# A change to a kernel

A Trainium2 kernel in raw Bass. Each change is traced through the code before it is run; then its result is given, and at the end why.

## The inputs

The reference program's inputs, by name, type and shape:

~~~text
x: float32 [4, 512, 128]
ctx_1024: float32 [4, 77, 128]
mask_BxS2_bf1: bool [4, 77]
L0_xattn_Wq: float32 [128, 128]
L0_xattn_bq: float32 [128]
L0_xattn_Wk: float32 [128, 128]
L0_xattn_bk: float32 [128]
L0_xattn_Wv: float32 [128, 128]
L0_xattn_bv: float32 [128]
L0_xattn_Wo: float32 [128, 128]
L0_xattn_bo: float32 [128]
L0_ffn_in_proj_w: float32 [384, 128]
L0_ffn_in_proj_b: float32 [384]
L0_ffn_out_proj_w: float32 [128, 128]
L0_ffn_out_proj_b: float32 [128]
L0_ffn_ln1_g: float32 [128]
L0_ffn_ln1_b: float32 [128]
L0_ffn_ln2_g: float32 [128]
L0_ffn_ln2_b: float32 [128]
L0_ffn_wg: float32 [128, 8]
L0_ffn_w1: float32 [8, 128, 512]
L0_ffn_b1: float32 [8, 512]
L0_ffn_w2: float32 [8, 512, 128]
L0_ffn_b2: float32 [8, 128]
L1_xattn_Wq: float32 [128, 128]
L1_xattn_Wk: float32 [128, 128]
L1_ffn_W_r: float32 [128, 128]
L1_ffn_W_k: float32 [128, 128]
L1_ffn_W_v: float32 [128, 128]
L1_ffn_mu_r: float32 [128]
L1_ffn_mu_k: float32 [128]
~~~

## The kernel

This version passes the check below. Parts that the changes do not touch are left out, as marked.

~~~python
from contextlib import ExitStack
import concourse.bass as bass
from concourse import mybir
P = 128
B, SEQ, D = 4, 512, 128
NJ = SEQ // P
NT = B * NJ
KEYS = 77
H, HD = 16, 8
G = 4
HG = H // G
GW = HG * KEYS
# ... lines 13 to 19 stand in the diff
E, FF = 8, 512
FC = FF // P
# ... lines 22 to 26 left out
GONE = -3.0e38
# ... lines 28 to 30 left out
U8 = mybir.dt.uint8
# ... lines 32 to 39 stand in the diff
    at, out = 0, {}
    for name, width in widths.items():
        out[name] = ap[:, at:at + width]
        at += width
    return out
def fill_parts():
    import numpy as np
    rest = np.float32(MASK_FILL / SCALE)
    out = []
    for _ in range(3):
        top = (rest.view(np.uint32) & np.uint32(0xFFFF0000)).view(np.float32)
# ... lines 51 to 57 stand in the diff
        def pb(name, shape, dt=F32):
            return stack.enter_context(nc.psum_tensor(name, shape, dt))
        def sem(name):
            return stack.enter_context(nc.semaphore(name))
# ... lines 62 to 74 stand in the diff
        x1 = sb("x1", [P, NT, D])
# ... lines 76 to 95 stand in the diff
            mv[n] = sb(f"mv_{n}", [P, B, 2])
# ... lines 97 to 101 left out
        mx0 = sb("mx0", [P, H])
        d0 = sb("d0", [P, H, KEYS])
        e0 = sb("e0", [P, SW])
        pT = sb("pT", [P, NCH, P])
        rden = sb("rden", [P, H])
        at0 = sb("at0", [P, D])
# ... lines 108 to 131 left out
        w1T = area_a[:, 0:FC * E * D].rearrange("p (c e n) -> p c e n", c=FC, e=E)
        w2 = area_b[:, 0:FC * E * D].rearrange("p (c e n) -> p c e n", c=FC, e=E)
        seen_early = sb("seen_early", [P, EARLY, E])
        b1T = sb("b1T", [P, FC, E])
        b1z = sb("b1z", [P, FC, E * E])
        b2 = sb("b2", [E, D])
        w12 = sb("w12", [P, E, D])
        b12 = sb("b12", [E, D])
        omu = sb("omu", [P, 2])
        wr_now = sb("wr_now", [P, D])
        wr_prev = sb("wr_prev", [P, D])
        wk_now = sb("wk_now", [P, D])
        wk_prev = sb("wk_prev", [P, D])
        cur = sb("cur", [P, D + E])
# ... lines 146 to 152 stand in the diff
        lsq = sb("lsq", [P, 3])
        lvar = sb("lvar", [P, 3])
        lrs = sb("lrs", [P, 3])
        lnm = sb("lnm", [P, 3])
# ... lines 157 to 163 stand in the diff
        mxc = sb("mxc", [P, 2, H])
        dif = d0
        cut = area_b[:, 1 * SW:2 * SW].rearrange("p (h k) -> p h k", h=H)
        ex1 = area_b[:, 2 * SW:3 * SW].rearrange("p (h k) -> p h k", h=H)
        p1 = e0
        pT1 = pT
        rden1 = sb("rden1", [P, H])
        att1 = sb("att1", [P, D])
        x3 = sb("x3", [P, 2, D])
# ... lines 173 to 178 left out
        psS = pb("psS", [P, G, 512])
# ... lines 180 to 188 stand in the diff
        gates_set w12_made w12_stored b1_spread b12_made b12_stored cur_set kcur_set c_turned c_copied
# ... lines 190 to 195 left out
        def hold(e, semaphore, value, alone=False):
            if isinstance(value, int):
                if value > 0:
                    e.wait_ge(semaphore, value)
                return
            if not alone:
                e.wait_ge(s["constants_set"], 1)
            e.wait_ge(semaphore, value)
            if alone:
                e.sem_inc(s["passed"], 1)
# ... lines 206 to 222 stand in the diff
            e.wait_ge(s["stored"], 16 * NT)
        @block.gpsimd
        def _(e):
            e.memset(ones[:], 1.0).then_inc(s["constants_set"], 1)
            e.memset(expo[:], -0.5).then_inc(s["constants_set"], 1)
# ... lines 228 to 244 stand in the diff
                e.tensor_tensor(rstd[k][:], veps[k][:], expo[:], ALU.pow).then_inc(s[k + "_rstd"], 1)
# ... lines 246 to 256 stand in the diff
                    hold(e, s["m_res"], j)
                    e.tensor_tensor(zob[:], zt[:], Rw["ob"][:, None, :].broadcast_to([P, B, D]), ALU.add).then_inc(s["zob_made"], 1)
                def xbias():
                    hold(e, s["q_z"], B * j + B, alone=True)
                    for b in range(B):
                        e.tensor_tensor(x1[:, NJ * b + j], x1[:, NJ * b + j], Rw["b2"], ALU.add).then_inc(s["x1_biased"], 1)
# ... lines 263 to 272 left out
                steps = dict(zrstd=lambda: rstd_of("m", 2 * j), zbias=zbias, xbias=xbias, yrstd=lambda: rstd_of("m", 2 * j + 1),
                             yaffine=affine, ystore=store)
# ... lines 275 to 328 left out
            def mix(t, par):
# ... lines 330 to 332 left out
                def end():
                    hold(e, s["f_one"], t + 1)
                    hold(e, s["f_vv"], t + 1)
                    e.tensor_tensor(vv, vv, er, ALU.mult).then_inc(s["f_mul"], 1)
                    hold(e, s["f_mul"], t + 1)
                    hold(e, s["stored"], 16 * t)
                    e.tensor_tensor(fin[:], x3[:, par], vv, ALU.add).then_inc(s["f_fin"], 1)
                return dict(scale4=ln_scalars(2, t, s["n4_sq"], s["n4_step"], s["n4_nm"]), half=one, end=end)
            hand_over(e, among=among, experts=experts, query=query, weigh=weigh)
# ... lines 342 to 357 stand in the diff
                    hold(e, s["h_q"], j)
                    e.activation(xnT.rearrange("p b n -> p (b n)"), psM0, ACT.Copy).then_inc(s["h_xnT"], 1)
                def queries():
                    hold(e, s["h_q"], j + 1)
                    hold(e, s["s_made"], B * j)
                    e.activation(q0T.rearrange("p b n -> p (b n)"), psM0, ACT.Identity, bias=Cl["bq"]).then_inc(s["h_qT"], 1)
# ... lines 364 to 394 left out
                    def f():
                        hold(e, s[ready], j + 1)
                        hold(e, s["lg_made"], j)
                        e.activation(mT.rearrange("p b n -> p (b n)"), psM1, ACT.Copy).then_inc(s[done], 1)
# ... lines 399 to 428 left out
                    def f():
                        if n == 0:
                            hold(e, s["mty"], t)
                        hold(e, s["mb_made"], 4 * t + n + 2)
                        if n == 0:
                            e.activation(mparts[:, E], psM0[:, 0:D], ACT.Copy)
                        lo, hi, at = [(0, 3, D), (3, 7, 0), (7, 8, 0)][n]
                        for x_ in range(lo, hi):
                            ins = e.activation(mparts[:, x_], psM0[:, at + (x_ - lo) * D:at + (x_ - lo + 1) * D], ACT.Copy,
                                               scale=cur[:, D + x_:D + x_ + 1])
                        ins.then_inc(s["mb_out"], 1)
# ... lines 440 to 475 left out
                    def f():
                        if g == 0:
                            hold(e, s["a_made"], t)
                        hold(e, s["p_turned"], 3 * t + g + 1)
                        if g < 2:
                            e.activation(pT1[:, 4 * g:4 * g + 4].rearrange("p c n -> p (c n)"), psT[:, 0], ACT.Copy)\
                                .then_inc(s["p_copied"], 1)
                        else:
                            e.activation(pT1[:, 8], psT[:, 0, 0:P], ACT.Copy)
                            e.activation(pT1[0:LAST, 9], psT[0:LAST, 0, P:2 * P], ACT.Copy).then_inc(s["p_copied"], 1)
                    return f
                return dict(exp=a, sign=b, copy0=c(0), copy1=c(1), copy2=c(2))
            def mix(t, par):
# ... lines 489 to 504 left out
                def value():
                    hold(e, s["f_v"], t + 1)
                    hold(e, s["f_fin"], t)
                    e.activation(vv, psT[:, 1, 3 * P:4 * P], ACT.Copy).then_inc(s["f_vv"], 1)
                return dict(sum4=a1, square4=a2, norm4=a3, shift=shift, acts=acts, fvalue=value)
            hand_over(e, among=among, experts=experts, query=query, kept=kept, weigh=weigh)
# ... lines 511 to 547 stand in the diff
                hold(e, s[k + "_stats"], B * n + B, alone=True)
# ... lines 549 to 551 left out
                e.tensor_scalar(veps[k][:], mv[k][:, :, 1], EPS, None, ALU.add).then_inc(s[k + "_veps"], 1)
            def normalise(k, dst, src, n, n_out):
                hold(e, s[k + "_rstd"], n + 1)
                for b in range(B):
# ... lines 556 to 561 stand in the diff
                    hold(e, s["h_turned"], j)
                    normalise("x", xn, lambda b: x1[:, NJ * b + j], j, s["h_xn"])
                def tile(b):
# ... lines 565 to 576 left out
                    def second():
                        hold(e, s["t_turned"], 3 * u + 2)
                        hold(e, s["pv_made"], u)
                        e.tensor_copy(pT[:, 4:8].rearrange("p c n -> p (c n)"), psT[:, 1]).then_inc(s["t_copiedV"], 1)
# ... lines 581 to 590 stand in the diff
                        hold(e, s["o_proj"], u + 1)
                        e.tensor_tensor(x1[:, t], psM0[:, 384:512], x1[:, t], ALU.add).then_inc(s["x1_made"], 1)
                    return {f"mx{b}": highest, f"sub{b}": subtract, f"cb{b}": second, f"nm{b}": norm, f"x{b}": add}
                steps = dict(hstats=hstats, hnorm=hnorm)
# ... lines 595 to 604 stand in the diff
                    hold(e, s["y_n"], B * j)
                    hold(e, s["x1_made"], B * j + B)
                    statistics("m", lambda b: x1[:, NJ * b + j], 2 * j)
                def znorm():
# ... lines 609 to 612 left out
                    def f():
                        hold(e, s["q_made"], B * j + b + 1)
                        if b == 0:
                            hold(e, s["m_pv"], B * j)
                        e.tensor_tensor(qkv[:, b], psM1[:, 0:3 * D], Rw["inb"], ALU.add).then_inc(s["q_stored"], 1)
                    return f
                def product(l):
                    def f():
                        hold(e, s["q_stored"], B * j + B)
                        hold(e, s["m_o"], B * j)
                        e.tensor_tensor(prod[:, l].rearrange("p (m n) -> p m n", m=B),
                                        qkv[:, l, None, 0:D].broadcast_to([P, B, D]),
                                        qkv[:, :, D:2 * D], ALU.mult).then_inc(s["m_prod"], 1)
                    return f
                def weighed(l):
                    def f():
                        hold(e, s["m_w"], j + 1)
                        hold(e, s["m_sc"], B * j + l + 1)
                        e.tensor_tensor(prod[:, l].rearrange("p (h d m) -> p h d m", h=MH, m=B),
                                        qkv[:, :, 2 * D:3 * D].rearrange("p m (h d) -> p h d m", h=MH),
                                        sc[:, l].rearrange("p m h -> p h m")[:, :, None, :].broadcast_to([P, MH, MHD, B]),
                                        ALU.mult).then_inc(s["m_pv"], 1)
                    return f
                def dot(l):
                    def f():
                        if l == 0:
                            hold(e, s["m_pv"], B * j)
                        hold(e, s["m_prod"], B * j + l + 1)
                        e.tensor_reduce(sc[:, l].rearrange("p m h -> p (m h)"), prod[:, l].rearrange("p (m d) -> p m d", d=MHD),
                                        AX, ALU.add).then_inc(s["m_sc"], 1)
# ... lines 643 to 656 left out
                    def f():
                        if l == 0:
                            hold(e, s["y_made"], j)
                        hold(e, s["m_pv"], B * j + l + 1)
                        e.tensor_reduce(oo[:, l], prod[:, l].rearrange("p (n m) -> p n m", m=B), AX, ALU.add).then_inc(s["m_o"], 1)
# ... lines 662 to 680 left out
                    e.tensor_tensor(gp[:], geq[:], C["prio"][:, None, :].broadcast_to([P, B, E]), ALU.mult).then_inc(s["g_step"], 1)
# ... lines 682 to 744 left out
                    def f():
                        for h in range(H):
                            if h % 4 == 0:
                                e.wait_ge(s["topk_step"], n[0] - 3 + h // 4)
                            ins = e.match_replace(left[:, h], top[:, r, h], (left if r else scores_sb[par])[:, h], GONE)
                            if h % 4 == 3:
                                ins.then_inc(s["topk_step"] if (r or h < H - 1) else s["topk_step"], 1)
                        n[0] += 4
# ... lines 753 to 771 left out
                return out_
# ... lines 773 to 782 stand in the diff
            run_tiles(e, topk=topk, value=value)
        @block.tensor
# ... lines 785 to 815 stand in the diff
                ins.then_inc(done, 1)
            def attend(j, par):
                def hturn():
# ... lines 819 to 821 left out
                def hq():
                    hold(e, s["h_xnT"], j + 1)
                    mm(psM0, Wt["wq0"], xnT.rearrange("p b n -> p (b n)"), start=True, stop=True).then_inc(s["h_q"], 1)
# ... lines 825 to 837 stand in the diff
                            if g == 0:
                                hold(e, s["s_exp"], u + 1)
                                hold(e, s["t_copiedA"], 3 * u)
                            elif g == 1:
                                hold(e, s["t_copiedV"], u)
                            else:
                                hold(e, s["t_copiedA"], 3 * u + 1)
                            for c in range(4 * g, min(4 * g + 4, NCH)):
                                w = P if c < NCH - 1 else LAST
                                ins = tr(psT[0:w, g % 2, (c % 4) * P:(c % 4 + 1) * P], e0[:, c * P:c * P + w], ident)
                            ins.then_inc(s["t_turned"], 1)
                        return f
                    def value():
# ... lines 851 to 859 stand in the diff
                        tr(psM0[:, 256:384], at0[:], ident).then_inc(s["o_turned"], 1)
                    def project():
                        hold(e, s["o_T"], u + 1)
                        mm(psM0[:, 384:512], at0T[:], Wt["wo0"], start=True, stop=True).then_inc(s["o_proj"], 1)
                    return {f"s{b}": scores, f"ta{b}": turn(0), f"tb{b}": turn(1), f"tc{b}": turn(2), f"v{b}": value,
                            f"ot{b}": oturn, f"op{b}": project}
                steps = dict(hturn=hturn, hq=hq)
# ... lines 867 to 891 stand in the diff
                    if isinstance(j, int) and j == 0:
# ... lines 893 to 897 left out
                    def f():
                        hold(e, s["q_zT"], j + 1)
                        hold(e, s["q_stored"], B * j + b)
                        mm(psM1[:, 0:3 * D], mT[:, b], Wt["inw"], start=True, stop=True).then_inc(s["q_made"], 1)
                    return f
                def mturn():
# ... lines 904 to 906 left out
                def proj():
                    hold(e, s["m_oT"], j + 1)
                    for b in range(B):
                        ins = mm(psM1[:, b * P:(b + 1) * P], mT[:, b], Wt["outw"], start=True, stop=True)
# ... lines 911 to 920 left out
                steps = dict(zturn=zturn, mturn=mturn, proj=proj, yturn=yturn, lg=logits)
# ... lines 922 to 925 left out
            def gates_of(early):
                def places():
                    bank, n, upto = (psM0, EARLY, seen_early) if early else (psM1, NT, seen_to[1])
# ... lines 929 to 935 left out
                    mm(bank[:, 0:n * E], ones[:], upto.rearrange("p t e -> p (t e)"), start=False, stop=True).then_inc(s["pos_made"], 1)
                return dict(places=places)
            e.wait_ge(s["w12_stored"], 2)
# ... lines 939 to 944 stand in the diff
                    hold(e, s["n2_out"], t)
                    tr(psM0[:, 0:P], cur[:, 0:D], ident)
                    tr(psM0[0:E, P:2 * P], cur[:, D:D + E], ident).then_inc(s["c_turned"], 1)
                def moe(n):
                    def f():
# ... lines 950 to 954 left out
                        else:
                            hold(e, s["mb_out"], 3 * t + n)
                            lo, hi = ((3, 7), (7, 8))[n - 1]
# ... lines 958 to 982 left out
            def weigh(t, par):
                def turn(g):
                    def f():
                        if g == 0:
                            hold(e, s["p_set"], t + 1)
                        hold(e, s["p_copied"], 3 * t + g)
                        for c in range(4 * g, min(4 * g + 4, NCH)):
                            w = P if c < NCH - 1 else LAST
                            ins = tr(psT[0:w, 0, (c % 4) * P:(c % 4 + 1) * P], p1[:, c * P:c * P + w], ident)
                        ins.then_inc(s["p_turned"], 1)
                    return f
                return dict(turn0=turn(0), turn1=turn(1), turn2=turn(2))
            def value(t, par):
                def times():
                    if isinstance(t, int) and t == 0:
                        e.wait_ge(s["gates_set"], 2)
                    hold(e, s["p_copied"], 3 * t + 3)
# ... lines 1000 to 1007 stand in the diff
                def turn():
# ... lines 1009 to 1011 left out
                    tr(psT[:, 1, 0:P], zf, ident).then_inc(s["f_turned"], 1)
                def up():
# ... lines 1014 to 1018 left out
                    mm(psT[:, 1, 2 * P:3 * P], prev, wr_prev[:], start=False, stop=True, skip_group_check=True).then_inc(s["f_kr"], 1)
                def down():
                    hold(e, s["f_sq"], t + 1)
                    mm(psT[:, 1, 3 * P:4 * P], ka, Wt["wv"], start=True, stop=True, skip_group_check=True).then_inc(s["f_v"], 1)
                return dict(fturn=turn, up=up, down=down)
# ... lines 1024 to 1035 stand in the diff
keep down norm3 max2 sum2 copy0 zturn square2 zT turn1 ask scale2 fvalue copy1 qT mark2 turn2 max3 end
scores norm2 ends affine copy2""".split()
# ... lines 1038 to 1054 left out
        steps = {}
# ... lines 1056 to 1071 left out
def hand_over(e, among, gates=None, **stages):
    steps = dict(among(NJ - 1, (NJ - 1) % 2))
# ... lines 1074 to 1087 left out
def kernel(**inputs):
    import numpy as np
    import concourse.bacc as bacc
# ... lines 1091 to 1111 stand in the diff
    rows = np.concatenate([a["L0_xattn_bo"], a["L0_ffn_in_proj_b"], a["L0_ffn_out_proj_b"], a["L0_ffn_ln1_g"],
# ... lines 1113 to 1121 stand in the diff
        w2=a["L0_ffn_w2"].reshape(E, FC, P, D).transpose(2, 1, 0, 3),
# ... lines 1123 to 1133 left out
~~~

## The check

Each version is built for the chip and then run in the instruction-level simulator with its race detector on. The run must end, and the outputs must be finite and agree with the reference within bounds. A version can fail by a data race, a semaphore race, a deadlock, NaN or inf, wrong values, a read of memory that it has not written, or a refusal by the build. The simulator fills memory that was never written with NaN and refuses most reads of bytes that still belong to an earlier tile.

## Change 1, to the kernel above

~~~diff
--- before.py
+++ after.py
@@ -13,7 +13,13 @@
 SW = H * KEYS
 NCH = -(-SW // P)
 LAST = SW - (NCH - 1) * P
-VW = D + H
+VC = 3
+VE = HD + 1
+VW = H * VE
+VB = VC * VE
+REP = 3 * KEYS
+FIRST = [min(c * P // KEYS, H - VC) for c in range(NCH)]
+SHIFT = [c * P % KEYS for c in range(NCH)]
 TOPK = 32
 EARLY = NJ - 1
 MH, MHD = 4, 32
@@ -32,8 +38,9 @@
 ALU = mybir.AluOpType
 ACT = mybir.ActivationFunctionType
 AX = mybir.AxisListType.X
-CONSTS = dict(ident=P, tri=P, blk=HG, prio=E, notfirst=NT, headmask=NCH * VW)
-WEIGHTS = dict(wk0=D, wv0=D, wq0=D, wo0=D, inw=3 * D, outw=D, wq1=D, wk1=D, wr=D, wk=D, wv=D, wg=E)
+CONSTS = dict(ident=P, tri=P, blk=HG, prio=E, notfirst=NT, vmask=NCH * VC * HD, dmask=NCH * VC)
+EARLY_W = dict(wk0=D, wk1=D, wv0=D, wq0=D, wo0=D)
+WEIGHTS = dict(inw=3 * D, outw=D, wq1=D, wr=D, wk=D, wv=D, wg=E)
 COLS = dict(bq=1, bk=1, bv=1, mur=1, muk=1)
 ROWS = dict(bo=D, inb=3 * D, ob=D, g1=D, b1=D, g2=D, b2=D)
 def parts(ap, widths):
@@ -51,7 +58,7 @@
         out.append(float(top))
         rest = np.float32(rest - top)
     return out
-def build(nc, x, ctxT, mask, consts_d, weights_d, cols_d, rows_d, b1T_d, b2_d, w1T_d, w2_d, out):
+def build(nc, x, ctxT, mask, consts_d, early_d, weights_d, cols_d, rows_d, vblk1_d, b1T_d, b2_d, w1T_d, w2_d, out):
     with ExitStack() as stack:
         def sb(name, shape, dt=F32):
             return stack.enter_context(nc.sbuf_tensor(name, shape, dt))
@@ -62,13 +69,14 @@
         consts = sb("consts", [P, sum(CONSTS.values())])
         C = parts(consts, CONSTS)
         weights = sb("weights", [P, sum(WEIGHTS.values())])
-        Wt = parts(weights, WEIGHTS)
+        early = sb("early", [P, sum(EARLY_W.values())])
+        Wt = parts(weights, WEIGHTS) | parts(early, EARLY_W)
         cols = sb("cols", [P, len(COLS)])
         Cl = parts(cols, COLS)
         rows = sb("rows", [P, sum(ROWS.values())])
         Rw = parts(rows, ROWS)
         ident, tri, blk = C["ident"], C["tri"], C["blk"]
-        headmask = C["headmask"].rearrange("p (c n) -> p c n", n=VW)
+        vmask = C["vmask"].rearrange("p (n d) -> p n d", d=HD)
         ones = sb("ones", [P, P])
         expo = sb("expo", [P, HG])
         tiny = sb("tiny", [P, 1])
@@ -76,20 +84,19 @@
         yg = sb("yg", [P, NT, D + E])
         hT = sb("hT", [P, 2, B, P])
         x2 = hT.rearrange("p n b c -> p (n b) c")
-        ctx_sb = sb("ctx_sb", [P, B, KEYS])
+        ctx_sb = sb("ctx_sb", [P, B, REP])
         area_a = sb("area_a", [P, 4 * SW])
-        area_b = sb("area_b", [P, B * NCH * P])
-        ctxrep = area_b.rearrange("p (b n) -> p b n", b=B)
+        area_b = sb("area_b", [P, FC * E * D])
         mask_u8 = sb("mask_u8", [P, B, KEYS], U8)
         mask_f = sb("mask_f", [P, B, KEYS])
-        mrow = sb("mrow", [65, B, HG, KEYS], BF16)
+        mrow = sb("mrow", [65, B, KEYS], BF16)
         mones = sb("mones", [65, P], BF16)
         k0 = sb("k0", [P, B, KEYS])
         k1 = sb("k1", [P, B, KEYS])
         kblk0 = sb("kblk0", [P, B, HG, KEYS])
         kblk1 = sb("kblk1", [P, B, HG, KEYS])
-        vblk0 = sb("vblk0", [P, B, NCH, VW])
-        vblk1 = sb("vblk1", [P, B, NCH, VW])
+        vblk0 = sb("vblk0", [P, B, NCH, VB])
+        vblk1 = sb("vblk1", [P, B, NCH, VB])
         stats, mv, veps, rstd = {}, {}, {}, {}
         for n in ("x", "m"):
             stats[n] = sb(f"stats_{n}", [P, B, 6])
@@ -146,7 +153,7 @@
         kcur = sb("kcur", [P, GW])
         y1T = sb("y1T", [P, P])
         gT = sb("gT", [E, P])
-        mparts = C["headmask"][:, 0:(E + 1) * D].rearrange("p (e n) -> p e n", n=D)
+        mparts = sb("mparts", [P, E + 1, D])
         junk = xn[:, 0:3]
         lsum = sb("lsum", [P, 3])
         lneg = sb("lneg", [P, 3])
@@ -157,7 +164,7 @@
         yn = Wt["wk0"]
         z2 = Wt["wv0"]
         z2T = Wt["wk1"]
-        q1T = C["headmask"][:, (E + 1) * D:(E + 2) * D]
+        q1T = Wt["wq0"]
         scores_sb = [area_a[:, n * SW:(n + 1) * SW].rearrange("p (h k) -> p h k", h=H) for n in range(2)]
         left = area_b[:, 0 * SW:1 * SW].rearrange("p (h k) -> p h k", h=H)
         top = sb("top", [P, TOPK // 8, H, 8])
@@ -180,9 +187,10 @@
         psT = pb("psT", [P, 2, 512])
         psM = pb("psM", [P, 2, 512])
         psM0, psM1 = psM[:, 0], psM[:, 1]
+        pv0, pv1 = (bank[:, 0:VW].rearrange("p (h n) -> p h n", n=VE) for bank in (psM0, psM1))
         scores_ps = psS[:, :, 0:GW].rearrange("p g (i k) -> p g i k", k=KEYS)
-        names = """x_in b_in ctx_in mask_in consts_in weights_in w1_in w2_in k0_made k1_made k0_copied k1_copied mask_cast
-        mrow_made k0_masked kblk0_made kblk1_made ctx_rep v_turned v_masked den_cols xbo_made h_xn h_turned
+        names = """x_in b_in ctx_in mask_in consts_in weights_in w1_in w2_in vblk1_in x_rest rows_in early_in k0_made k1_made k0_copied k1_copied mask_cast
+        mrow_made k0_masked kblk0_made kblk1_made v_turned v_masked den_cols xbo_made h_xn h_turned
         h_xnT h_q h_qT s_made s_max s_sub s_exp t_turned t_copiedA t_copiedV pv_made pv_den pv_norm o_turned
         o_T o_proj x1_made q_z q_turned q_zT q_made q_stored zob_made m_prod m_sc m_sub m_exp m_w m_pv m_o
         m_turned m_oT m_proj m_res y_n y_g y_made y_stored y_turned y_T lg_made g_d g_exp seen pos_made
@@ -206,17 +214,21 @@
         block = stack.enter_context(nc.Block())
         @block.sync
         def _(e):
-            e.dma_start(ctx_sb[:], ctxT).then_inc(s["ctx_in"], 16)
-            e.dma_start(weights[:], weights_d).then_inc(s["weights_in"], 16)
-            e.dma_start(cols[:], cols_d).then_inc(s["weights_in"], 16)
+            xt = x1.rearrange("p (b j) d -> p b j d", b=B)
+            xd = x.rearrange("p (b j) d -> p b j d", b=B)
+            e.dma_start(xt[:, :, 0], xd[:, :, 0]).then_inc(s["x_in"], 16)
+            e.dma_start(early[:], early_d).then_inc(s["early_in"], 16)
+            e.dma_start(cols[:], cols_d).then_inc(s["early_in"], 16)
             e.dma_start(mask_u8[:], mask.broadcast_to([P, B * KEYS]).rearrange("p (b k) -> p b k", b=B)).then_inc(s["mask_in"], 16)
-            e.dma_start(x1[:], x).then_inc(s["x_in"], 16)
-            e.dma_start(rows[:], rows_d.broadcast_to([P, sum(ROWS.values())])).then_inc(s["x_in"], 16)
+            e.dma_start(rows[:], rows_d.broadcast_to([P, sum(ROWS.values())])).then_inc(s["rows_in"], 16)
+            for j in range(1, NJ):
+                e.dma_start(xt[:, :, j], xd[:, :, j]).then_inc(s["x_rest"], 16)
             e.dma_start(b1T[:], b1T_d).then_inc(s["b_in"], 16)
             e.dma_start(b2[:], b2_d).then_inc(s["b_in"], 16)
+            e.dma_start(weights[:], weights_d).then_inc(s["weights_in"], 16)
             e.dma_start(w1T, w1T_d).then_inc(s["w1_in"], 16)
-            e.wait_ge(s["v_turned"], 2 * B * 3)
             e.dma_start(w2, w2_d).then_inc(s["w2_in"], 16)
+            e.dma_start(vblk1[:], vblk1_d).then_inc(s["vblk1_in"], 16)
             with e.Fori(0, NT) as t:
                 hold(e, s["f_fin"], t + 1)
                 e.dma_start(out[t], fin[:]).then_inc(s["stored"], 16)
@@ -228,17 +240,11 @@
             e.memset(tiny[:], TINY).then_inc(s["constants_set"], 1)
             e.memset(mones[:], 1.0).then_inc(s["constants_set"], 1)
             e.memset(mrow[:], 0.0).then_inc(s["constants_set"], 1)
-            e.memset(ctxrep[:, :, SW:], 0.0).then_inc(s["constants_set"], 1)
             e.memset(b1z[:], 0.0).then_inc(s["constants_set"], 1)
             e.memset(zfT[:], 0.0).then_inc(s["constants_set"], 1)
             e.wait_ge(s["consts_in"], 16)
-            for v in (vblk0, vblk1):
-                for b in range(B):
-                    e.tensor_copy(v[:, b, :, D:VW], headmask[:, :, D:VW]).then_inc(s["den_cols"], 1)
-            e.wait_ge(s["k1_copied"], 1)
-            for b in range(B):
-                e.tensor_tensor(kblk1[:, b], k1[:, b, None, :].broadcast_to([P, HG, KEYS]),
-                                blk[:, :, None].broadcast_to([P, HG, KEYS]), ALU.mult).then_inc(s["kblk1_made"], 1)
+            e.tensor_copy(vblk0.rearrange("p b c (i n) -> p b (c i) n", n=VE)[:, :, :, HD],
+                          C["dmask"][:, None, :].broadcast_to([P, B, NCH * VC])).then_inc(s["den_cols"], 1)
             e.wait_ge(s["constants_set"], 2)
             def rstd_of(k, n):
                 hold(e, s[k + "_veps"], n + 1)
@@ -246,11 +252,19 @@
             def attend(j, par):
                 def bias():
                     if isinstance(j, int) and j == 0:
-                        e.wait_ge(s["x_in"], 32)
+                        e.wait_ge(s["rows_in"], 16)
                     hold(e, s["h_xn"], B * j + B, alone=True)
                     for b in range(B):
                         e.tensor_tensor(x1[:, NJ * b + j], x1[:, NJ * b + j], Rw["bo"], ALU.add).then_inc(s["xbo_made"], 1)
-                return dict(hrstd=lambda: rstd_of("x", j), bias=bias)
+                steps = dict(hrstd=lambda: rstd_of("x", j), bias=bias)
+                if isinstance(j, int) and j == 0:
+                    def blocks():
+                        e.wait_ge(s["k1_copied"], 1)
+                        for b in range(B):
+                            e.tensor_tensor(kblk1[:, b], k1[:, b, None, :].broadcast_to([P, HG, KEYS]),
+                                            blk[:, :, None].broadcast_to([P, HG, KEYS]), ALU.mult).then_inc(s["kblk1_made"], 1)
+                    steps["kblk1"] = blocks
+                return steps
             def among(j, par):
                 def zbias():
                     hold(e, s["q_z"], B * j + B)
@@ -342,16 +356,13 @@
             run_tiles(e, experts=experts, query=query, weigh=weigh, value=value, mix=mix)
         @block.scalar
         def _(e):
+            e.dma_start(ctx_sb[:], ctxT).then_inc(s["ctx_in"], 16)
             e.dma_start(consts[:], consts_d).then_inc(s["consts_in"], 16)
-            e.wait_ge(s["weights_in"], 32)
+            e.wait_ge(s["early_in"], 32)
             e.wait_ge(s["k0_made"], 1)
             e.activation(k0.rearrange("p b k -> p (b k)"), psM0[:, 0:B * KEYS], ACT.Identity, bias=Cl["bk"]).then_inc(s["k0_copied"], 1)
             e.wait_ge(s["k1_made"], 1)
             e.activation(k1.rearrange("p b k -> p (b k)"), psM1[:, 0:B * KEYS], ACT.Copy).then_inc(s["k1_copied"], 1)
-            e.wait_ge(s["ctx_in"], 16)
-            for b in range(B):
-                e.activation(ctxrep[:, b, 0:SW].rearrange("p (h k) -> p h k", k=KEYS),
-                             ctx_sb[:, b, None, :].broadcast_to([P, H, KEYS]), ACT.Copy).then_inc(s["ctx_rep"], 1)
             def attend(j, par):
                 def turned():
                     hold(e, s["h_turned"], j + 1)
@@ -511,37 +522,6 @@
             run_tiles(e, experts=experts, query=query, kept=kept, weigh=weigh, mix=mix)
         @block.vector
         def _(e):
-            fills = fill_parts()
-            e.wait_ge(s["mask_in"], 16)
-            e.tensor_copy(mask_f[:], mask_u8[:]).then_inc(s["mask_cast"], 1)
-            e.wait_ge(s["mask_cast"], 1)
-            e.wait_ge(s["constants_set"], 5)
-            for n, f in enumerate(fills):
-                for i in range(HG):
-                    e.tensor_scalar(mrow[32 * n:32 * n + 1, :, i, :], mask_f[32 * n:32 * n + 1], -f, f, ALU.mult, ALU.add)\
-                        .then_inc(s["mrow_made"], 1)
-            e.wait_ge(s["k0_copied"], 1)
-            e.tensor_tensor(k0[:], k0[:], mask_f[:], ALU.mult).then_inc(s["k0_masked"], 1)
-            e.wait_ge(s["k0_masked"], 1)
-            e.wait_ge(s["consts_in"], 16)
-            for b in range(B):
-                e.tensor_tensor(kblk0[:, b], k0[:, b, None, :].broadcast_to([P, HG, KEYS]),
-                                blk[:, :, None].broadcast_to([P, HG, KEYS]), ALU.mult).then_inc(s["kblk0_made"], 1)
-            for n in range(2 * B * 3):
-                v, b, g = (vblk0, vblk1)[n // (3 * B)], n // 3 % B, n % 3
-                lo, hi = 4 * g, min(4 * g + 4, NCH)
-                e.wait_ge(s["v_turned"], n + 1)
-                e.tensor_tensor(v[:, b, lo:hi, 0:D], psT[:, n % 2, 0:(hi - lo) * P].rearrange("p (c n) -> p c n", n=P),
-                                headmask[:, lo:hi, 0:D], ALU.mult).then_inc(s["v_masked"], 1)
-            e.wait_ge(s["constants_set"], 7)
-            e.wait_ge(s["b_in"], 32)
-            e.tensor_copy(b1z[:, :, ::E + 1], b1T[:]).then_inc(s["b1_spread"], 1)
-            e.wait_ge(s["weights_in"], 32)
-            e.tensor_scalar(omu[:], cols[:, 3:5], -1.0, 1.0, ALU.mult, ALU.add).then_inc(s["b1_spread"], 1)
-            e.wait_ge(s["b1_spread"], 2)
-            for dst, w, c in ((wr_now, "wr", Cl["mur"]), (wr_prev, "wr", omu[:, 0:1]), (wk_now, "wk", Cl["muk"]), (wk_prev, "wk", omu[:, 1:2])):
-                e.tensor_scalar(dst[:], Wt[w], c, None, ALU.mult).then_inc(s["b1_spread"], 1)
-            e.wait_ge(s["x_in"], 32)
             def statistics(k, src, n):
                 for b in range(B):
                     e.bn_stats(stats[k][:, b], src(b)).then_inc(s[k + "_stats"], 1)
@@ -556,6 +536,8 @@
                     e.tensor_scalar(dst[:, b], src(b), mv[k][:, b, 0:1], rstd[k][:, b:b + 1], ALU.subtract, ALU.mult).then_inc(n_out, 1)
             def attend(j, par):
                 def hstats():
+                    if isinstance(j, int) and j == 0:
+                        e.wait_ge(s["x_in"], 16)
                     hold(e, s["h_xn"], B * j)
                     statistics("x", lambda b: x1[:, NJ * b + j], j)
                 def hnorm():
@@ -581,10 +563,10 @@
                     def norm():
                         hold(e, s["pv_made"], u + 1)
                         hold(e, s["pv_norm"], u)
-                        e.reciprocal(rden[:], psM0[:, D:VW]).then_inc(s["pv_den"], 1)
+                        e.reciprocal(rden[:], pv0[:, :, HD]).then_inc(s["pv_den"], 1)
                         hold(e, s["pv_den"], u + 1)
                         hold(e, s["o_turned"], u)
-                        e.tensor_tensor(at0.rearrange("p (h d) -> p h d", h=H), psM0[:, 0:D].rearrange("p (h d) -> p h d", h=H),
+                        e.tensor_tensor(at0.rearrange("p (h d) -> p h d", h=H), pv0[:, :, 0:HD],
                                         rden[:, :, None].broadcast_to([P, H, HD]), ALU.mult).then_inc(s["pv_norm"], 1)
                     def add():
                         hold(e, s["xbo_made"], B * j + B)
@@ -595,10 +577,45 @@
                 for b in range(B):
                     steps.update(tile(b))
                 if isinstance(j, int) and j == 0:
+                    def masks():
+                        e.wait_ge(s["mask_in"], 16)
+                        e.tensor_copy(mask_f[:], mask_u8[:]).then_inc(s["mask_cast"], 1)
+                        e.wait_ge(s["mask_cast"], 1)
+                        e.wait_ge(s["constants_set"], 5)
+                        for n, f in enumerate(fill_parts()):
+                            e.tensor_scalar(mrow[32 * n:32 * n + 1], mask_f[32 * n:32 * n + 1], -f, f, ALU.mult, ALU.add)\
+                                .then_inc(s["mrow_made"], 1)
+                    def blocks():
+                        e.wait_ge(s["k0_copied"], 1)
+                        e.tensor_tensor(k0[:], k0[:], mask_f[:], ALU.mult).then_inc(s["k0_masked"], 1)
+                        e.wait_ge(s["k0_masked"], 1)
+                        e.wait_ge(s["consts_in"], 16)
+                        for b in range(B):
+                            e.tensor_tensor(kblk0[:, b], k0[:, b, None, :].broadcast_to([P, HG, KEYS]),
+                                            blk[:, :, None].broadcast_to([P, HG, KEYS]), ALU.mult).then_inc(s["kblk0_made"], 1)
+                    def values(b):
+                        def f():
+                            e.wait_ge(s["v_turned"], b + 1)
+                            e.tensor_tensor(vblk0[:, b].rearrange("p c (i n) -> p (c i) n", n=VE)[:, :, 0:HD],
+                                            psM1[:, b % 2 * 256:b % 2 * 256 + NCH * VC * HD].rearrange("p (n d) -> p n d", d=HD),
+                                            vmask, ALU.mult).then_inc(s["v_masked"], 1)
+                        return f
+                    def mixed():
+                        e.wait_ge(s["constants_set"], 7)
+                        e.wait_ge(s["b_in"], 32)
+                        e.tensor_copy(b1z[:, :, ::E + 1], b1T[:]).then_inc(s["b1_spread"], 1)
+                        e.wait_ge(s["weights_in"], 16)
+                        e.wait_ge(s["early_in"], 32)
+                        e.tensor_scalar(omu[:], cols[:, 3:5], -1.0, 1.0, ALU.mult, ALU.add).then_inc(s["b1_spread"], 1)
+                        e.wait_ge(s["b1_spread"], 2)
+                        for dst, w, c in ((wr_now, "wr", Cl["mur"]), (wr_prev, "wr", omu[:, 0:1]), (wk_now, "wk", Cl["muk"]), (wk_prev, "wk", omu[:, 1:2])):
+                            e.tensor_scalar(dst[:], Wt[w], c, None, ALU.mult).then_inc(s["b1_spread"], 1)
+                        e.wait_ge(s["x_rest"], 16 * (NJ - 1))
+                        e.wait_ge(s["rows_in"], 16)
                     def bias():
                         e.wait_ge(s["b12_made"], 1)
                         e.tensor_tensor(b12[:], psM1[0:E, 0:D], b2[:], ALU.add).then_inc(s["b12_stored"], 1)
-                    steps["b12c"] = bias
+                    steps.update(masks=masks, kblk=blocks, wmix=mixed, b12c=bias, **{f"vm{b}": values(b) for b in range(B)})
                 return steps
             def among(j, par):
                 def zstats():
@@ -773,10 +790,10 @@
             def value(t, par):
                 def a():
                     hold(e, s["a_made"], t + 1)
-                    e.reciprocal(rden1[:], psM1[:, D:VW]).then_inc(s["a_den"], 1)
+                    e.reciprocal(rden1[:], pv1[:, :, HD]).then_inc(s["a_den"], 1)
                     hold(e, s["a_den"], t + 1)
                     hold(e, s["x3_set"], t)
-                    e.tensor_tensor(att1.rearrange("p (h d) -> p h d", h=H), psM1[:, 0:D].rearrange("p (h d) -> p h d", h=H),
+                    e.tensor_tensor(att1.rearrange("p (h d) -> p h d", h=H), pv1[:, :, 0:HD],
                                     rden1[:, :, None].broadcast_to([P, H, HD]), ALU.mult).then_inc(s["a_norm"], 1)
                 return dict(norm=a)
             hand_over(e, among=among, topk=topk, gates=gates_of)
@@ -785,31 +802,12 @@
         def _(e):
             mm, tr = e.matmul, e.transpose
             e.wait_ge(s["ctx_in"], 16)
-            e.wait_ge(s["weights_in"], 32)
-            keys = ctx_sb.rearrange("p b k -> p (b k)")
+            e.wait_ge(s["early_in"], 32)
+            keys = ctx_sb[:, :, 0:KEYS]
             mm(psM0[:, 0:B * KEYS], Wt["wk0"], keys, start=True, stop=True).then_inc(s["k0_made"], 1)
             mm(psM1[:, 0:B * KEYS], Wt["wk1"], keys, start=True, stop=True).then_inc(s["k1_made"], 1)
-            e.wait_ge(s["constants_set"], 6)
             e.wait_ge(s["consts_in"], 16)
-            for n in range(2 * B * 3):
-                b, g = n // 3 % B, n % 3
-                e.wait_ge(s["ctx_rep"], b + 1)
-                if n >= 2:
-                    e.wait_ge(s["v_masked"], n - 1)
-                for c in range(4 * g, min(4 * g + 4, NCH)):
-                    dst = psT[:, n % 2, (c % 4) * P:(c % 4 + 1) * P]
-                    if n < 3 * B:
-                        ins = mm(dst, ctxrep[:, b, c * P:(c + 1) * P], Wt["wv0"], start=True, stop=True)
-                    else:
-                        ins = tr(dst, ctxrep[:, b, c * P:(c + 1) * P], ident)
-                ins.then_inc(s["v_turned"], 1)
-            e.wait_ge(s["kblk0_made"], B)
-            e.wait_ge(s["mrow_made"], 3 * HG)
-            e.wait_ge(s["constants_set"], 4)
             e.wait_ge(s["k0_copied"], 1)
-            e.wait_ge(s["k1_copied"], 1)
-            e.wait_ge(s["v_masked"], 2 * B * 3)
-            e.wait_ge(s["den_cols"], 2 * B)
             def turn4(bank, src, done):
                 for b in range(B):
                     ins = tr(bank[:, b * P:(b + 1) * P], src[:, b], ident)
@@ -825,13 +823,17 @@
                 def tile(b):
                     u = B * j + b
                     def scores():
+                        if isinstance(u, int) and u == 0:
+                            e.wait_ge(s["kblk0_made"], B)
+                            e.wait_ge(s["mrow_made"], 3)
+                            e.wait_ge(s["constants_set"], 4)
                         hold(e, s["h_qT"], j + 1)
                         hold(e, s["s_sub"], u)
                         for g in range(G):
                             mm(psS[:, g, 0:GW], q0T[32 * g:32 * g + 32, b], kblk0[32 * g:32 * g + 32, b].rearrange("p i k -> p (i k)"),
                                start=True, stop=False)
                         for g in range(G):
-                            ins = mm(psS[:, g, 0:GW], mones[:], mrow[:, b].rearrange("p i k -> p (i k)"), start=False, stop=True)
+                            ins = mm(psS[:, g, 0:GW], mones[:], mrow[:, b, None, :].broadcast_to([65, HG, KEYS]), start=False, stop=True)
                         ins.then_inc(s["s_made"], 1)
                     def turn(g):
                         def f():
@@ -851,9 +853,13 @@
                         hold(e, s["t_copiedA"], 3 * u + 3)
                         hold(e, s["t_copiedV"], u + 1)
                         hold(e, s["x1_made"], u)
+                        if isinstance(j, int) and j == 0:
+                            e.wait_ge(s["v_masked"], b + 1)
+                            e.wait_ge(s["den_cols"], 1)
                         for c in range(NCH):
                             w = P if c < NCH - 1 else LAST
-                            ins = mm(psM0[:, 0:VW], pT[0:w, c], vblk0[0:w, b, c], start=(c == 0), stop=(c == NCH - 1))
+                            ins = mm(psM0[:, FIRST[c] * VE:FIRST[c] * VE + VB], pT[0:w, c], vblk0[0:w, b, c], start=(c == 0),
+                                     stop=(c == NCH - 1), skip_group_check=True)
                         ins.then_inc(s["pv_made"], 1)
                     def oturn():
                         hold(e, s["pv_norm"], u + 1)
@@ -867,25 +873,45 @@
                 for b in range(B):
                     steps.update(tile(b))
                 if isinstance(j, int) and j == 0:
-                    def merged(n):
+                    def spread(b):
                         def f():
-                            e.wait_ge(s["w1_in"], 16)
-                            e.wait_ge(s["w2_in"], 16)
-                            hold(e, s["w12_stored"], n)
-                            for x_ in range(4 * n, 4 * n + 4):
-                                for c in range(FC):
-                                    ins = mm(psM1[:, (x_ % 4) * D:(x_ % 4 + 1) * D], w1T[:, c, x_], w2[:, c, x_], start=(c == 0), stop=(c == FC - 1))
-                            ins.then_inc(s["w12_made"], 1)
+                            if b == 0:
+                                e.wait_ge(s["k1_copied"], 1)
+                            if b >= 2:
+                                e.wait_ge(s["v_masked"], b - 1)
+                            for c in range(NCH):
+                                at = b % 2 * 256 + c * VC * HD
+                                ins = mm(psM1[:, at:at + VC * HD], ctx_sb[:, b, SHIFT[c]:SHIFT[c] + P],
+                                         Wt["wv0"][:, FIRST[c] * HD:(FIRST[c] + VC) * HD], start=True, stop=True)
+                            ins.then_inc(s["v_turned"], 1)
                         return f
-                    def bias():
-                        e.wait_ge(s["w12_stored"], 2)
-                        e.wait_ge(s["b1_spread"], 1)
-                        for x_ in range(E):
+                    def merged(x_):
+                        def f():
+                            if x_ == 0:
+                                e.wait_ge(s["w1_in"], 16)
+                                e.wait_ge(s["w2_in"], 16)
+                                e.wait_ge(s["v_masked"], B)
+                            if x_ == 4:
+                                e.wait_ge(s["w12_stored"], 1)
+                            for c in range(FC):
+                                ins = mm(psM1[:, (x_ % 4) * D:(x_ % 4 + 1) * D], w1T[:, c, x_], w2[:, c, x_], start=(c == 0), stop=(c == FC - 1))
+                            if x_ % 4 == 3:
+                                ins.then_inc(s["w12_made"], 1)
+                        return f
+                    def bias(x_):
+                        def f():
+                            if x_ == 0:
+                                e.wait_ge(s["w12_stored"], 2)
+                                e.wait_ge(s["b1_spread"], 1)
                             for c in range(FC):
                                 ins = mm(psM1[0:E, 0:D], b1z[:, c, x_ * E:(x_ + 1) * E], w2[:, c, x_],
                                          start=(x_ == 0 and c == 0), stop=(x_ == E - 1 and c == FC - 1))
-                        ins.then_inc(s["b12_made"], 1)
-                    steps.update(w12a=merged(0), w12b=merged(1), b12=bias)
+                            if x_ == E - 1:
+                                ins.then_inc(s["b12_made"], 1)
+                                e.wait_ge(s["weights_in"], 16)
+                        return f
+                    steps.update({f"vb{b}": spread(b) for b in range(B)}, **{f"wa{x_}": merged(x_) for x_ in range(E)},
+                                 **{f"bb{x_}": bias(x_) for x_ in range(E)})
                 return steps
             def among(j, par):
                 def zturn():
@@ -939,6 +965,7 @@
             e.wait_ge(s["b12_stored"], 1)
             e.wait_ge(s["b1_spread"], 6)
             e.wait_ge(s["kblk1_made"], B)
+            e.wait_ge(s["vblk1_in"], 16)
             def experts(t, par):
                 def turn():
                     hold(e, s["cur_set"], t + 1)
@@ -1000,8 +1027,8 @@
                     hold(e, s["a_norm"], t)
                     for c in range(NCH):
                         w = P if c < NCH - 1 else LAST
-                        ins = mm(psM1[:, 0:VW], pT1[0:w, c], vblk1[0:w, t // NJ, c], start=(c == 0), stop=(c == NCH - 1),
-                                 skip_group_check=True)
+                        ins = mm(psM1[:, FIRST[c] * VE:FIRST[c] * VE + VB], pT1[0:w, c], vblk1[0:w, t // NJ, c], start=(c == 0),
+                                 stop=(c == NCH - 1), skip_group_check=True)
                     ins.then_inc(s["a_made"], 1)
                 return dict(value=times)
             def mix(t, par):
@@ -1024,12 +1051,12 @@
             hand_over(e, among=among, gates=gates_of, experts=experts, query=query, weigh=weigh)
             run_tiles(e, experts=experts, query=query, weigh=weigh, value=value, mix=mix)
 GROUP_AHEAD = dict(attend=0, among=-1)
-GROUP_ORDER = """hstats zstats hrstd hnorm hturn hT zrstd znorm zturn hq zT q0 qs0 hqT s0 w12a mx0 sub0 q1 s1 w12b qs1 q2
-exp0 w12c0 mx1 ta0 qs2 q3 tb0 sub1 ca0 qs3 cb0 qk0 tc0 s2 b12 bias qk1 dot0 qk2 dot1 cc0 qk3 dot2 mx2 dot3
-v0 nm0 exp1 w12c1 ta1 ca1 soft tb1 cb1 ot0 mexp oT0 tc1 op0 softw x0 wv0 cc1 sub2 v1 wv1 zbias tot0 wv2
-tot1 exp2 s3 wv3 tot2 ta2 nm1 ot1 tot3 tb2 mturn ca2 oT1 mx3 op1 cb2 b12c xbias x1 tc2 sub3 mTc proj res
-cc2 v2 yrstd exp3 ta3 nm2 ynorm ca3 ot2 tb3 cb3 tc3 oT2 yaffine op2 x2 cc3 v3 ystore yturn yT nm3 ot3 lg
-oT3 gdiff op3 x3 gexp gate""".split()
+GROUP_ORDER = """hstats masks zstats hrstd hnorm hturn kblk hT zrstd znorm zturn hq zT q0 qs0 hqT s0 vb0 vb1 mx0 sub0 q1 vm0 s1 vm1
+vb2 vb3 kblk1 qs1 q2 exp0 mx1 ta0 qs2 q3 tb0 sub1 vm2 vm3 ca0 qs3 cb0 qk0 tc0 s2 wmix bias qk1 dot0 qk2 dot1 cc0 qk3 dot2
+mx2 dot3 v0 nm0 exp1 wa0 ta1 ca1 soft tb1 wa1 cb1 ot0 mexp oT0 tc1 wa2 op0 softw x0 wv0 cc1 sub2 wa3 w12c0 v1 wv1 zbias tot0 wv2
+tot1 exp2 s3 wa4 wv3 tot2 ta2 wa5 nm1 ot1 tot3 tb2 mturn wa6 ca2 oT1 mx3 op1 wa7 w12c1 cb2 xbias x1 tc2 sub3 mTc proj bb0 res
+cc2 bb1 v2 bb2 yrstd exp3 ta3 bb3 nm2 ynorm ca3 ot2 bb4 tb3 cb3 bb5 tc3 oT2 yaffine op2 bb6 x2 cc3 bb7 b12c v3 ystore yturn yT
+nm3 ot3 lg oT3 gdiff op3 x3 gexp gate""".split()
 TILE_AHEAD = dict(experts=3, query=2, kept=1, topk=0, weigh=-1, value=-2, mix=-3)
 TILE_ORDER = """load max0 sum4 turn square4 scale4 norm4 sum3 fturn copy dif cut mark0 moe0 free keys shift up max1
 square3 scale3 gated0 moe1 exp value gated1 moe2 sign mark1 product gated2 acts half total norm turn0 x3
@@ -1091,21 +1118,29 @@
     from concourse.bass_utils import run_bass_kernel_spmd as run
     a = {k: np.asarray(v) for k, v in inputs.items()}
     f32 = np.float32
-    head = np.arange(NCH * P) // KEYS
-    cols_of = np.arange(VW)
-    own = np.where(cols_of < D, cols_of // HD, cols_of - D)
-    headmask = (head[:, None] == own[None, :]).astype(f32).reshape(NCH, P, VW).transpose(1, 0, 2).reshape(P, -1)
+    row = np.arange(NCH * P)
+    head = np.where(row < SW, row // KEYS, H).reshape(NCH, P)
+    own = (head[:, :, None] == np.array(FIRST)[:, None, None] + np.arange(VC)).astype(f32)
+    ctx = a["ctx_1024"]
+    laid = np.zeros((NCH, P, B, VC, VE), f32)
+    for c in range(NCH):
+        for i in range(VC):
+            at = (FIRST[c] + i) * HD
+            rows_of = np.flatnonzero(own[c, :, i])
+            laid[c, rows_of, :, i, 0:HD] = ctx[:, row[c * P + rows_of] % KEYS, at:at + HD].transpose(1, 0, 2)
+            laid[c, rows_of, :, i, HD] = 1.0
     consts = np.concatenate([
         np.eye(P, dtype=f32),
         np.triu(np.ones((P, P), f32), 1) - 1,
         (np.arange(P)[:, None] % 32 // HD == np.arange(HG)[None, :]).astype(f32),
         np.broadcast_to(np.arange(E, 0, -1, dtype=f32), (P, E)),
         np.broadcast_to((np.arange(NT) % NJ != 0).astype(f32), (P, NT)),
-        headmask,
+        np.broadcast_to(own[..., None], (NCH, P, VC, HD)).transpose(1, 0, 2, 3).reshape(P, -1),
+        own.transpose(1, 0, 2).reshape(P, -1),
     ], axis=1)
+    early = np.concatenate([a["L0_xattn_Wk"].T, a["L1_xattn_Wk"].T, a["L0_xattn_Wv"].T, a["L0_xattn_Wq"].T, a["L0_xattn_Wo"].T], axis=1)
     weights = np.concatenate([
-        a["L0_xattn_Wk"].T, a["L0_xattn_Wv"].T, a["L0_xattn_Wq"].T, a["L0_xattn_Wo"].T, a["L0_ffn_in_proj_w"].T,
-        a["L0_ffn_out_proj_w"].T, a["L1_xattn_Wq"].T, a["L1_xattn_Wk"].T, a["L1_ffn_W_r"].T, a["L1_ffn_W_k"].T,
+        a["L0_ffn_in_proj_w"].T, a["L0_ffn_out_proj_w"].T, a["L1_xattn_Wq"].T, a["L1_ffn_W_r"].T, a["L1_ffn_W_k"].T,
         a["L1_ffn_W_v"].T, a["L0_ffn_wg"],
     ], axis=1)
     cols = np.stack([a["L0_xattn_bq"], a["L0_xattn_bk"], a["L0_xattn_bv"], a["L1_ffn_mu_r"], a["L1_ffn_mu_k"]], axis=1)
@@ -1113,9 +1148,9 @@
                            a["L0_ffn_ln1_b"], a["L0_ffn_ln2_g"], a["L0_ffn_ln2_b"]])[None, :]
     arrays = dict(
         x=a["x"].reshape(NT, P, D).transpose(1, 0, 2),
-        ctxT=a["ctx_1024"].transpose(2, 0, 1),
+        ctxT=np.concatenate([ctx.transpose(2, 0, 1)] * 3, axis=2),
         mask=a["mask_BxS2_bf1"].view(np.uint8).reshape(1, B * KEYS),
-        consts=consts, weights=weights, cols=cols, rows=rows,
+        consts=consts, early=early, weights=weights, cols=cols, rows=rows, vblk1=laid.transpose(1, 2, 0, 3, 4).reshape(P, B, NCH, VB),
         b1T=a["L0_ffn_b1"].reshape(E, FC, P).transpose(2, 1, 0),
         b2=a["L0_ffn_b2"],
         w1T=a["L0_ffn_w1"].reshape(E, D, FC, P).transpose(3, 2, 0, 1),
~~~

### Trace

1. Hunks in order.
 - Constants: VE=9, VW=144, VB=27, REP=231, NCH=10, LAST=80; FIRST and SHIFT are new; weights split into `early` and `weights`.
 - Buffers: `ctx_sb` holds three copies, `area_b` shrinks to 4096 floats, `mrow` loses its repeat, `vblk0/1` are [P,4,10,27], `mparts` is its own tensor, `q1T` aliases `wq0`.
 - PSUM views `pv0`, `pv1`; semaphores `vblk1_in`, `x_rest`, `rows_in`, `early_in` added.
 - Sync and scalar DMAs are re-ordered; `vblk1` is loaded from DRAM.
 - GpSimd: `ctxrep` memset gone, `den_cols` is one copy, `kblk1` becomes a step.
 - Vector: prologue becomes steps `masks`, `kblk`, `vm0`..`vm3`, `wmix`; `norm` reads `pv0`/`pv1`.
 - Tensor: prologue becomes `vb0`..`vb3` on `psM1`; merged weights split as `wa*`, `bb*`; value products write 27-column windows.
 - GROUP_ORDER and host arrays follow.

2. Does every head land in its chunk's window? FIRST is 0,1,3,4,6,8,9,11,13,13. A chunk of 128 rows from offset at most 76 ends before 204, so three heads of 77 rows suffice. Chunk 9 starts at row 1152, head 14, offset 74; its window is heads 13 to 15. `SHIFT[c]:SHIFT[c]+P` ends at 202 at most inside 231, and column s+p of three copies is key (s+p)%77. Rows past SW get head 16 in `own`, hence zero, and only 80 rows are used. Indices close.

3. Does the windowed accumulation add correctly? Chunk 0 uses `start=(c == 0)` on columns 0:27, chunk 1 writes 9:36 without start, the last 117:144. The Trainium skill (PSUM) states that the first flag clears the bits over the whole bank, and later matmuls overwrite where the bit is clear and add where it is set. Columns 0:144 are all covered. Other data in `psM0` at 256:512 is finished: `value` holds `x1_made` at u. Closed.

4. Are `vblk0`, `vblk1` fully written? `vm{b}` writes columns 0:8 of each nine, `den_cols` writes column 8 for all B at once from `dmask` [P,30]. `value` for j==0 waits `v_masked` b+1 and `den_cols` 1. `vblk1` arrives whole by DMA and the tensor queue waits `vblk1_in` 16 before tiles. The single `den_cols` copy is [P,4,30] on both sides. Closed.

5. Constants count: memsets are now ones, expo, tiny, mones, mrow, b1z, zfT: seven. `masks` waits 5 (mrow), `scores` waits 4 (mones), `wmix` waits 7. The visible waits are reachable. `mrow_made` is 3, one per part, and `scores` waits 3.

6. DMA waits: `early_in` 32 is two full DMAs, `x_rest` 48 is three, `rows_in` 16 and `x_in` 16 one each. Only full totals are awaited, so no partial fill can pass. `hstats` for j=0 reads only the j=0 slices that the first DMA fills; later slices are covered by `wmix` waiting `x_rest` on the same Vector queue before group 1.

7. Aliases: `q1T` on `wq0` is written for tiles, after the attend groups read `wq0` with `hq`; its result depends on later tensor work. The last view over `area_b`, `ex1`, ends at 3696 of 4096. Space shrinks: `vblk` loses over 37 KB per partition while `mparts` adds 4.6 KB.

8. Deadlock for j=0, with `among` one group behind, so `q0` and its like are absent in the first attend group. Tensor order: `s0 vb0 vb1 s1 vb2 vb3`. Vector order: `mx0 sub0 vm0 vm1 mx1 sub1 vm2 vm3`. `s1` needs `sub0`; `vb2` needs `v_masked` 1 from `vm0`; `vb3` needs 2; `vm2` needs `vb2`. All precede. `wa4` waits `w12_stored` 1, with `w12c0` placed after `wa3`; the sync queue no longer waits for `v_turned`. No cycle is visible.

9. Now `psM1` in the spread. It writes `at = b % 2 * 256 + c * VC * HD`: batches 0 and 2 use columns 0:240, batches 1 and 3 use 256:496. All 512 columns are one 2 KiB bank. The removed code used `psT[:, n % 2]`, two banks. Before `vb0`, `k1_copied` closes scalar's read of this bank.

10. Who orders tensor writes and Vector reads of that bank? `vb0` increments `v_turned` to 1, then `vb1` follows with no wait, as the only guard is `if b >= 2: e.wait_ge(s["v_masked"], b - 1)`. `vm0` waits only `v_turned` 1 and reads columns 0:240. So `vm0` and `vb1` have no order: `vb1` does not wait for `vm0`, and `vm0` does not wait for `v_turned` 2.

11. Middle trips: `vb2` waits `v_masked` 1, writes 0:240, while `vm1` waits `v_turned` 2 and reads 256:496; unordered again. `vb3` waits `v_masked` 2 while `vm2` waits `v_turned` 3; unordered. Bytes are disjoint in each pair, and same-byte reuse is ordered (`vb2` after `vm0`, `vb3` after `vm1`). The Trainium skill (PSUM) says a different address in the same bank and quadrant still collides, and that guards must be by bank and quadrant. All pairs cover all partitions.

12. Could another chain order them? Before `vm0`, Vector waits `s_made` 1 from `s0`, which precedes `vb0`; that says nothing about `vb1`. `s1` between `vb1` and `vb2` waits `s_sub` 1, which is before `vm0`, so it does not cover `vm1`. For `vm2`, `mx1` waits for `s1`, which precedes `vb3`. No chain closes it. Timing may separate them: `mx0` and `sub0` over 1232 columns delay `vm0`, and eight score matmuls delay `vb2`. A detector acting on actual overlap could stay silent.

13. Remaining places: `wa0` waits `v_masked` B, so merged weights enter `psM1` after all reads; `wa4` and `bb0` wait for the stores. The order between the `b12c` read and the next `psM1` writer rests on omitted lines.

14. Shapes: `keys` is a [P,4,77] moving operand into 308 columns; the broadcast `mrow` has 308 elements with a zero step. Both are counts and steps on the free dimension, within 512 columns.

15. Forecast: the value windows, counts and waits hold. The fault found is half-bank double buffering in `psM1`, where tensor writes and Vector reads of one bank are ordered by nothing. It is a PSUM bank conflict, possible rather than certain in time, met first at `vb1` against `vm0`. No other fault competes, so the forecast is a race report, with a pass if only real overlap or shared bytes count.

Verdict before the run: it fails with a data race (chance of passing: 40 in 100).

### Result

The version failed with a data race.

~~~text
PsumBankConflict: PSUM bank conflict (core 0): DVE READ(psM) and the earlier PE WRITE(psM) both use PSUM bank 7, partitions 0-31, and nothing orders them: the earlier instruction is PE instruction #35 and engine DVE is only synchronized with PE instructions through #25.
Prior Instruction I-4711 :  PE Matmult out=[dt.float32@psM_set+984:[[1024, 128], [1, 24]]] in=[dt.float32@early_set+360:[[640, 128], [1, 24]], dt.float32@ctx_sb_set+305:[[924, 128], [1, 128]]] start_tensor_calc=True stop_tensor_calc=True tile_size=(128, 128) tile_position=(0, 0)  update:S[v_turned]++1
Current Instruction I-2201 : DVE TensorTensor wait:S[v_turned]>=1 out=[dt.float32@vblk0_set:[[1080, 128], [9, 30], [1, 8]]] in=[dt.float32@psM_set+512:[[1024, 128], [1, 240]], dt.float32@consts_set+284:[[554, 128], [1, 240]]] op=AluOpType.mult  update:S[v_masked]++1
~~~

## Trying a fix

Steps 9 to 11 found it: `vb1` (PE #35) writes the upper half of `psM1`, bank 7, while `vm0` reads 0:240 after `v_turned` 1, covering PE only through #25. A repair must order every batch's write after the preceding read; the guard in `spread` covers all pairs.

~~~diff
--- before.py
+++ after.py
@@ -878,6 +878,6 @@
                             if b == 0:
                                 e.wait_ge(s["k1_copied"], 1)
-                            if b >= 2:
-                                e.wait_ge(s["v_masked"], b - 1)
+                            if b >= 1:
+                                e.wait_ge(s["v_masked"], b)
                             for c in range(NCH):
                                 at = b % 2 * 256 + c * VC * HD
~~~

Each `vb` now starts after the preceding `vm`, and each `vm` already waits for its own `vb`, so bank 7 has one user at a time. `vb3` now needs `vm2`, behind `mx1` and `sub1`; both depend on `s1`, which precedes `vb3`, and `sub1` likely on `exp0`, so no cycle shows. The main risk is a second fault in left-out lines of later stages, which this stop hid. Chance of passing: 77 in 100.

The patched version passed the check.

The run confirms that with `if b >= 1: e.wait_ge(s["v_masked"], b)` the check passes, so neither this race nor a deadlock remains there; it was not run on a chip. It cures the fault and gives up the overlap between one half's `vm` read and the next half's matmuls. The forecast's "both depend on `s1`" rests on left-out lines, as does its "likely on `exp0`". Its "must order every batch's write after the preceding read" is too strict: alternating two banks, as the removed code did, is another way to keep the engines apart.

## Why change 1 failed

The deciding rule, in the message and in the Trainium skill (PSUM), goes by bank and quadrant, so disjoint columns are no protection. Before the change the same one-behind wait was enough because `psT[:, n % 2]` alternated two banks: each wait covered the last read of the bank being rewritten. A chip would be harmed when the two overlap: that skill page reports error 1004 and mostly wrong data in colliding reads (not run).

The trace in hindsight. The forecast was right; steps 9 and 10 decided it. Step 2 is false in "ends at 202 at most": the largest SHIFT is 76 (chunk 3, 384 − 308), so the slice ends at 204, still inside 231. The result settles the doubt of step 12, that a detector "could stay silent": the message objects because "nothing orders them". The further pairs of step 11, `vm1` with `vb2` and `vm2` with `vb3`, follow from the printed waits, the second also from the left-out lines of `mx1` and `sub1`, but no run reported them; the patched version orders them with the same wait. Step 7 takes `ex1`, ending at 3696, as the last view over `area_b`; the printed `w2` ends at 4096, which still fits exactly. Step 7 on `q1T` and step 13 on the next writer of `psM1` after `b12c` rested partly on left-out lines.

To carry over. When a two-buffer scheme between any two of TensorE, VectorE and ScalarE moves from two PSUM banks into two halves of one, recheck each one-behind wait by bank and quadrant, since disjoint columns do not separate the engines.
